# A change to a kernel

A Trainium2 kernel in raw Bass. Each change is traced through the code before it is run; then its result is given, and at the end why.

## The inputs

From the reference program:

~~~python
kernel_name = 'mk_decoder_postln_d4_seqx_r8_cb5e9e'
~~~

The reference program's inputs, by name, type and shape:

~~~text
x: float32 [32, 128, 128]
ctx_768: float32 [32, 77, 96]
mask_BxS_bf1: bool [32, 128]
mask_BxS2_bf1: bool [32, 77]
L0_attn_W_Q: float32 [32, 128, 32]
L0_attn_W_K: float32 [32, 128, 32]
L0_attn_W_V: float32 [256, 128, 1]
L0_attn_W_O: float32 [256, 1, 128]
L0_attn_b_Q: float32 [32, 32]
L0_attn_b_K: float32 [32, 32]
L0_attn_b_V: float32 [256, 1]
L0_attn_virtual_k: float32 [16, 32, 32]
L0_attn_virtual_v: float32 [16, 256, 1]
L0_xattn_Wq: float32 [128, 512]
L0_xattn_Wk: float32 [96, 512]
L0_xattn_Wv: float32 [96, 512]
L0_xattn_Wo: float32 [512, 128]
L0_xattn_bo: float32 [128]
L0_ffn_norm_scale: float32 [128]
L0_ffn_gate_w: float32 [128, 8]
L0_ffn_gate_b: float32 [8]
L0_ffn_mlp1_w: float32 [8, 128, 512]
L0_ffn_mlp1_b: float32 [8, 512]
L0_ffn_mlp2_w: float32 [8, 256, 128]
L0_ffn_mlp2_b: float32 [8, 128]
L1_attn_Wq: float32 [128, 128]
L1_attn_bq: float32 [128]
L1_attn_Wk: float32 [128, 128]
L1_attn_bk: float32 [128]
L1_attn_Wv: float32 [128, 128]
L1_attn_bv: float32 [128]
L1_attn_Wo: float32 [128, 128]
L1_attn_bo: float32 [128]
L1_xattn_w_q: float32 [128, 128]
L1_xattn_b_q: float32 [128]
L1_xattn_w_k: float32 [96, 128]
L1_xattn_b_k: float32 [128]
L1_xattn_w_v: float32 [96, 128]
L1_xattn_b_v: float32 [128]
L1_xattn_w_o: float32 [128, 128]
L1_xattn_b_o: float32 [128]
L1_ffn_router_w: float32 [128, 8]
L1_ffn_w1: float32 [8, 128, 128]
L1_ffn_w2: float32 [8, 128, 128]
L1_ffn_shared_gate_up: float32 [128, 256]
L1_ffn_shared_down: float32 [128, 128]
L1_ffn_shared_gate_w: float32 [128, 1]
L2_attn_Wq: float32 [128, 1024]
L2_attn_Wk: float32 [128, 1024]
L2_attn_Wv: float32 [128, 1024]
L2_attn_Wg: float32 [128, 1024]
L2_attn_bg: float32 [1024]
L2_attn_Wo: float32 [1024, 128]
L2_attn_ln1_w: float32 [128]
L2_attn_ln1_b: float32 [128]
L2_attn_ln2_w: float32 [128]
L2_attn_ln2_b: float32 [128]
L2_attn_W1: float32 [128, 512]
L2_attn_b1: float32 [512]
L2_attn_W2: float32 [512, 128]
L2_attn_b2: float32 [128]
L2_xattn_Wq: float32 [128, 128]
L2_xattn_Wk: float32 [96, 128]
L2_xattn_Wv: float32 [96, 128]
L2_xattn_W_film_in: float32 [128, 256]
L2_xattn_b_film_in: float32 [256]
L2_xattn_W_film_out: float32 [128, 256]
L2_xattn_b_film_out: float32 [256]
L2_xattn_g_norm_in: float32 [128]
L2_xattn_b_norm_in: float32 [128]
L2_xattn_g_norm_out: float32 [128]
L2_xattn_b_norm_out: float32 [128]
L2_xattn_g_ffn: float32 [128]
L2_xattn_b_ffn: float32 [128]
L2_xattn_W1: float32 [128, 512]
L2_xattn_b1: float32 [512]
L2_xattn_W2: float32 [512, 128]
L2_xattn_b2: float32 [128]
L2_xattn_log_dt: float32 [128]
L2_xattn_A_re: float32 [128, 64]
L2_xattn_A_im: float32 [128, 64]
L2_xattn_C_re: float32 [128, 64]
L2_xattn_C_im: float32 [128, 64]
L2_xattn_D_skip: float32 [128]
L2_xattn_mod_gate: float32 []
L2_ffn_Wg: float32 [128, 8]
L2_ffn_W1: float32 [8, 128, 512]
L2_ffn_b1: float32 [8, 512]
L2_ffn_W2: float32 [8, 512, 128]
L2_ffn_b2: float32 [8, 128]
L3_attn_Wq: float32 [128, 128]
L3_attn_bq: float32 [128]
L3_attn_Wk: float32 [128, 128]
L3_attn_bk: float32 [128]
L3_attn_Wv: float32 [128, 128]
L3_attn_bv: float32 [128]
L3_xattn_Wq: float32 [128, 128]
L3_xattn_bq: float32 [128]
L3_xattn_Wk: float32 [128, 96]
L3_xattn_bk: float32 [128]
L3_xattn_Wv: float32 [128, 96]
L3_xattn_bv: float32 [128]
L3_xattn_Wo: float32 [128, 128]
L3_xattn_bo: float32 [128]
L3_ffn_scale: float32 [128]
L3_ffn_centroids: float32 [8, 128]
L3_ffn_up_w: float32 [8, 128, 512]
L3_ffn_down_w: float32 [8, 256, 128]
~~~

## The kernel

This version passes the check below. Parts that the changes do not touch are left out, as marked.

~~~python
import math
from collections import namedtuple
from contextlib import ExitStack, contextmanager
import concourse.bass as bass
from concourse import mybir
ACT = mybir.ActivationFunctionType
ALU = mybir.AluOpType
AXX = mybir.AxisListType.X
F32 = mybir.dt.float32
U8 = mybir.dt.uint8
BF16 = mybir.dt.bfloat16
B_ALL = 32
# ... lines 13 to 41 left out
def pe_transpose4(nc, tiles, bank, ident):
    for j, t in enumerate(tiles):
        ins = nc.tensor.transpose(bank[:, j * P:(j + 1) * P], t, ident)
# ... lines 45 to 48 left out
        ins = nc.vector.bn_stats(st[:, b, :], src[:, b, :])
# ... lines 50 to 52 left out
        ins = nc.vector.bn_aggr(mv[:, b, :], st[:, b, :])
    ins.then_inc(s.ln_var, 1)
def dve_ln_apply(nc, dve, E, s, k, src, dst, scale=None, shift=None):
# ... lines 56 to 60 left out
        ins = nc.vector.tensor_scalar(dst[:, b, :], src[:, b, :], mv[:, b, 0:1], rstd[:, b:b + 1],
                                      ALU.subtract, ALU.mult)
# ... lines 63 to 65 left out
        ins = nc.vector.tensor_tensor(dst, dst, bc(scale.unsqueeze(1), [P, GB, P]), ALU.mult)
        ins.then_inc(s.ln_core, 1)
        dve.wait_ge(s.ln_core, 2 * k + 2)
        ins = nc.vector.tensor_tensor(dst, dst, bc(shift.unsqueeze(1), [P, GB, P]), ALU.add)
    return ins
def dve_layernorm(nc, dve, E, s, k, src, dst, scale=None, shift=None):
# ... lines 72 to 88 left out
        ins = nc.vector.tensor_scalar(dst[:, b, :], src[:, b, :], mv[:, b, 0:1], rstd[:, b:b + 1], ALU.subtract, ALU.mult)
# ... lines 90 to 104 left out
    E.x_all = t("x_res", [P, B_ALL, P]); E.ctx_all = t("ctx_T", [DC, B_ALL, L])
    E.vmask_all = t("vmask8", [P, B_ALL, L], U8); E.tmask_all = t("tmask8", [P, B_ALL], U8)
    E.act_warm = t("act_warm", [P, 1])
    E.ln_stats = [t(f"ln_stats{i}", [P, GB, 6]) for i in range(8)]
    E.ln_mv = [t(f"ln_mv{i}", [P, GB, 2]) for i in range(8)]
    E.ln_std = [t(f"ln_std{i}", [P, GB]) for i in range(8)]
    E.ln_rstd = [t(f"ln_rstd{i}", [P, GB]) for i in range(8)]
    E.ps = ctx.enter_context(nc.psum_tensor("banks", [P, 8, 512], F32))
    def scratch(c):
        return lambda n, s: c.enter_context(nc.sbuf_tensor(f"{n}_{nc.next_id()}", s, F32))
    E.scratch = scratch
def l0_attn(nc, E):
    W, PS = E.w, E.ps
    NB = B_ALL
    H, D, DV, VK = 32, 32, 8, 16
# ... lines 120 to 122 left out
    NJ = H * D // P
# ... lines 124 to 135 left out
    with sublayer(nc, "cst vkc one xt_ps xt kq_ps raw flip0 flip1 cosm sinm rot v_ps v s_ps mx sub_a sub ex pt_ps pt z_ps shuf lnz rz zt o_ps res" + LN) as (s, ctx):
# ... lines 137 to 175 left out
        with nc.Block() as block:
            @block.tensor
            def _(pe):
                def produce(item, p):
                    bank = ring(item, p)
                    ring_free(pe, item, p)
                    if item == "X":
                        for b in range(PB):
                            ins = nc.tensor.transpose(bank[:, b * P:(b + 1) * P], E.x[:, p * PB + b, :], E.ident)
                        ins.then_inc(s.xt_ps, 1)
                    elif item == "V":
                        for b in range(PB):
                            ins = nc.tensor.matmul(bank[:, b * 256:(b + 1) * 256], XT[:, p % 2, b * P:(b + 1) * P], W.wv, start=True, stop=True)
# ... lines 189 to 216 left out
                def weights_T(n, c):
# ... lines 218 to 221 left out
                    for q in range(3):
                        ins = nc.tensor.transpose(ring(item, n)[:, q * P:(q + 1) * P], SM[:, n % 3, 3 * c + q, :], E.ident)
# ... lines 224 to 355 left out
            def _(dve):
                nc.vector.tensor_copy(MASK[:], bc(E.causal.unsqueeze(1), [P, 2, K]))
                nc.vector.tensor_copy(IDB[:], E.ident).then_inc(s.cst, 1)
# ... lines 359 to 425 left out
def l0_xattn(nc, E, prefetch=()):
    W, PS = E.w, E.ps
    H, D = 8, 64
    NJ = H * D // P
# ... lines 430 to 433 left out
    with sublayer(nc, "xt_ps xt u_ps ua ud vz pz rb s_ps mx sub ex sm rz nm pt_ps pt zt_ps zt o_ps res w_ld" + LN) as (s, ctx):
        sb = E.scratch(ctx)
        QT = sb("QT", [P, NJ, NB * P]); KT = sb("KT", [P, NJ, NB, 2, L]); VA = sb("VA", [P, NB, H * D])
# ... lines 437 to 441 left out
        def unit_out(u):
# ... lines 443 to 446 left out
            if kind == "v":
                return [(VA[0:L, a, :], PS[0:L, u % 4, :])]
# ... lines 449 to 454 left out
        with nc.Block() as block:
# ... lines 456 to 462 left out
            def _(pe):
                for g in range(NG):
                    pe_transpose4(nc, [E.x[:, g * GB + b, :] for b in range(GB)], PS[:, 4 + g, :], E.ident).then_inc(s.xt_ps, 1)
                for u, (kind, a, j) in enumerate(proj):
# ... lines 467 to 471 left out
                    elif kind == "v":
                        nc.tensor.matmul(PS[0:L, u % 4, :], E.ctxT[:, a, :], W.wv, start=True, stop=True).then_inc(s.u_ps, 1)
# ... lines 474 to 486 left out
                def transposes(t):
                    pe.wait_ge(s.nm, t + 1)
                    for a in range(2):
# ... lines 490 to 492 left out
                        for h in range(4):
                            ins = nc.tensor.transpose(PS[0:L, 4 + a, h * P:(h + 1) * P], SM[:, t % 3, 4 * a + h, :], E.ident)
                        ins.then_inc(s.pt_ps, 1)
                def mix(t):
                    if t >= 1:
                        pe.wait_ge(s.zt, t)
                    for a in range(2):
                        pe.wait_ge(s.pt, 2 * t + a + 1)
                        for h in range(4 * a, 4 * a + 4):
                            ins = nc.tensor.matmul(PS[h % 2 * D:(h % 2 + 1) * D, 6, h // 2 * P:(h // 2 + 1) * P], VA[:, t, h * D:(h + 1) * D],
# ... lines 503 to 554 left out
            def _(pool):
                nc.gpsimd.memset(VA[:], 0.0).then_inc(s.vz, 1)
# ... lines 557 to 605 left out
def moe(nc, E, kind, prefetch=(), store=None):
    W, PS = E.w, E.ps
# ... lines 608 to 642 left out
    with sublayer(nc, "rm_stats rm_var rm_m2 rm_ms rm_std rm_rstd tn two xt_ps xt cn cn_ps cn_row lg_ps lg lgz m8 m8m rep sel sub ex "
# ... lines 644 to 656 left out
        CN = sb("CN", [P, NE]); CNR = sb("CNR", [P, NE]); HALF = sb("HALF", [P, P]) if kind == "gated" else None
# ... lines 658 to 664 left out
        def side_free(pe, item):
# ... lines 666 to 673 left out
            elif before == "C":
# ... lines 675 to 679 left out
        with nc.Block() as block:
            @block.tensor
            def _(pe):
                def turn(gp):
                    for g in (2 * gp, 2 * gp + 1):
# ... lines 685 to 688 left out
                        pe_transpose4(nc, src, side(f"T{g}"), E.ident).then_inc(s.xt_ps, 1)
                def logits(gp):
# ... lines 691 to 696 left out
                    if kind == "gated" and gp == 0:
                        pe.wait_ge(s.cn, 1)
                        side_free(pe, "C0")
                        nc.tensor.matmul(side("C0")[:, 0:NE], HALF[:], CN[:], start=True, stop=True).then_inc(s.cn_ps, 1)
# ... lines 701 to 762 left out
                def spread_weights(gp):
                    pe.wait_ge(s.wt, gp + 1)
                    for g in (2 * gp, 2 * gp + 1):
                        side_free(pe, f"W{g}")
                        for b in range(GB):
                            ins = nc.tensor.transpose(side(f"W{g}")[0:NE, b * P:(b + 1) * P], WT[:, g * GB + b, :], E.ident)
# ... lines 769 to 970 left out
            def _(dve):
# ... lines 972 to 1118 left out
                if kind == "gated":
                    nc.vector.memset(HALF[:], -0.5)
# ... lines 1121 to 1182 left out
def routed(nc, E, kind, rows, results, prefetch=(), store=None):
    W, PS = E.w, E.ps
# ... lines 1185 to 1204 left out
    with sublayer(nc, "rm_stats rm_var rm_m2 rm_ms rm_std rm_rstd src xt_ps xt cn cn_ps cn_row lg_ps lg m8 m8m rep sel sub ex selx den rden wt "
# ... lines 1206 to 1220 left out
        CN = sb("CN", [P, NE]); CNR = sb("CNR", [P, NE]); HALF = sb("HALF", [P, P]) if kind == "gated" else None
# ... lines 1222 to 1263 left out
        with nc.Block() as block:
            @block.tensor
            def _(pe):
                def turn(gp):
                    for g in (2 * gp, 2 * gp + 1):
# ... lines 1269 to 1273 left out
                        pe_transpose4(nc, src, turn_bank(g), E.ident).then_inc(s.xt_ps, 1)
# ... lines 1275 to 1292 left out
                def spread(gp):
                    pe.wait_ge(s.wt, gp + 1)
                    for g in (2 * gp, 2 * gp + 1):
                        if g >= 1:
                            pe.wait_ge(s.wtt, g)
                        for b in range(GB):
                            ins = nc.tensor.transpose(PS[0:NE, 6, b * P:(b + 1) * P], WT[:, gp % 2, (g % 2) * GB + b, :], E.ident)
# ... lines 1300 to 1308 left out
                def turn_rows(j):
# ... lines 1310 to 1312 left out
                    nc.tensor.transpose(turned(j), XR[:, j % LD, 0:P], E.ident).then_inc(s.t_ps, 1)
# ... lines 1314 to 1333 left out
                if kind == "gated":
                    pe.wait_ge(s.cn, 1)
                    nc.tensor.matmul(PS[:, 5, 0:NE], HALF[:], CN[:], start=True, stop=True).then_inc(s.cn_ps, 1)
# ... lines 1337 to 1361 left out
            def _(sp):
# ... lines 1363 to 1367 left out
                for j in range(NT):
# ... lines 1369 to 1373 left out
                    sp.dma_start(XR[:, j % LD, :], rows[bass.ds(at[j % HELD], P), :]).then_inc(loads[j % LD], 16)
# ... lines 1375 to 1512 left out
            def _(pool):
                def move(gp):
# ... lines 1515 to 1520 left out
                    for i in range(PB):
                        t = gp * PB + i
                        for k in range(K):
                            nc.gpsimd.indirect_dma_start(out=rows, out_offset=bass.IndirectOffsetOnAxis(ap=IDX[:, k, t:t + 1], axis=0),
# ... lines 1525 to 1556 left out
            def _(dve):
# ... lines 1558 to 1777 left out
                if kind == "gated":
                    nc.vector.memset(HALF[:], -0.5)
# ... lines 1780 to 1836 left out
    E.moved_before = MOVED + 16 * K * NB
    E.stored_before = [n + 16 * len(range(o, NT, ST)) for o, n in enumerate(SENT)]
# ... lines 1839 to 1842 left out
def l1_attn(nc, E):
    W, PS = E.w, E.ps
    H, D = 16, 8
# ... lines 1846 to 1848 left out
    with sublayer(nc, "xt_ps xt q_ps k_ps v_ps mq rq kb mk eq ek qf kf v one kv_ps ks kvd n_ps den rz zn zt_ps zt o_ps rb res nb" + LN) as (s, ctx):
# ... lines 1850 to 1857 left out
        with nc.Block() as block:
            @block.tensor
            def _(pe):
                def turn(g):
                    if g >= 3:
                        pe.wait_ge(s.zt, g - 2)
                    pe_transpose4(nc, [E.x[:, g * GB + b, :] for b in range(GB)], bank_xt, E.ident).then_inc(s.xt_ps, 1)
                def project_in(g):
# ... lines 1866 to 1878 left out
                    for b in range(GB):
                        ins = nc.tensor.matmul(bank_v[:, b * P:(b + 1) * P], x[:, b * P:(b + 1) * P], W.wv, start=True, stop=True)
# ... lines 1881 to 1891 left out
                def turn_back(g):
                    pe.wait_ge(s.zn, g + 1)
                    pe.wait_ge(s.xt, min(g + 3, NG))
                    pe_transpose4(nc, [ZN[:, g % 2, b, :] for b in range(GB)], bank_xt, E.ident).then_inc(s.zt_ps, 1)
# ... lines 1896 to 2032 left out
def xattn16(nc, E, prefetch=()):
    W, PS = E.w, E.ps
    NB = B_ALL
    NG = NB // GB
    H, D = 16, 8
# ... lines 2038 to 2041 left out
    with sublayer(nc, "xt_ps xt k_ps k kd v_ps v one q_ps q s_ps mx sub ex sm rz nm pt_ps pt z_ps zt o_ps rb res w_ld" + LN) as (s, ctx):
# ... lines 2043 to 2070 left out
        with nc.Block() as block:
            @block.tensor
            def _(pe):
                def unit(g, u):
# ... lines 2075 to 2077 left out
                    if kind == "X":
                        pe_transpose4(nc, [E.x[:, g * GB + b, :] for b in range(GB)], bank, E.ident).then_inc(s.xt_ps, 1)
# ... lines 2080 to 2082 left out
                    elif kind == "V":
                        for b in range(GB):
                            ins = nc.tensor.matmul(bank[0:L, b * P:(b + 1) * P], E.ctxT[:, g * GB + b, :], W.wv, start=True, stop=True)
# ... lines 2086 to 2100 left out
                def weights_T(t, a):
# ... lines 2102 to 2105 left out
                    for c in range(4):
                        ins = nc.tensor.transpose(bank_of("T", k)[0:L, c * P:(c + 1) * P], SM[:, t % 3, 4 * c + a, :], E.ident)
# ... lines 2108 to 2264 left out
def gla(nc, E):
    W, PS = E.w, E.ps
    NG = B_ALL // GB
    D, C, NJ = 64, 64, 8
    HD = 2 * NJ * D
    HALF = NJ * D
# ... lines 2271 to 2274 left out
                     ("ss", c + 2), ("O", c), ("r", c + 2), ("DF", c + 1), ("V", c + 2), ("n", c + 2), ("SC", c + 1), ("OUT", c), ("rt", c + 2)):
            if 0 <= t < B_ALL:
                ORDER.append((n, t))
        for n, lead in (("st", 3), ("ap", 2), ("X", 1)):
            if (c + 2 + lead) % GB == 0 and 0 < (c + 2 + lead) // GB < NG:
                ORDER.append((n, (c + 2 + lead) // GB))
    UNITS = [u for u in ORDER if u[0].isupper()]
    POS = {u: k for k, u in enumerate(UNITS)}
    with sublayer(nc, "pair st var lnv rs nm xn xt gb u eg lg lm sq1 sq2 c1 c2 ss1 ss2 ssm lss rn n1 n2 va exs kqd rt dece dec t1 t2 qdt at s1 "
                      "o1 ot res") as (s, ctx):
        sb = E.scratch(ctx)
        ST = sb("ST", [P, GB, 6]); MV = sb("MV", [P, GB, 2]); LV = sb("LV", [P, GB]); RS = sb("RS", [P, GB]); NM = sb("NM", [P, GB])
        XN = sb("XN", [P, GB, P]); XT = sb("XT", [P, 2, GT])
        LA = sb("LA", [P, 2, HD]); T1 = sb("T1", [P, 2, HD]); T2 = sb("T2", [P, 2, HD]); VA = sb("VA", [P, 2, HD])
        SQ = sb("SQ", [P, 2, HD]); SS = sb("SS", [P, 2, 2, 2 * NJ]); RN = sb("RN", [P, 2, 2, 2 * NJ])
        LM = sb("LM", [P, 2, 2 * NJ]); EX = sb("EX", [P, HD]); KQ = sb("KQ", [P, HD])
        RT = sb("RT", [P, 2 * NJ, C]); DEC = sb("DEC", [P, 2 * NJ, C])
        T1T = sb("T1T", [P, NJ, P]); T2T = sb("T2T", [P, NJ, P])
        AT = sb("AT", [P, 2, NJ, C]); QDT = sb("QDT", [P, NJ, C]); S1 = sb("S1", [P, NJ, D]); OT = sb("OT", [P, NJ, P])
        def rows(k):
            return slice(C * k, C * (k + 1))
        def cols(o):
            return slice(HALF * o, HALF * (o + 1))
        def by_half(x):
            return x.rearrange("p (j o d) -> p o j d", o=2, d=D)
        def pair(u):
            k = POS[u]
            return PS[:, 2 * (k % 4):2 * (k % 4) + 2, :].rearrange("p a n -> p (a n)")
        def ready(eng, u):
            eng.wait_ge(s.pair, POS[u] + 1)
        def freed(eng, n, t):
            if n == "X":
                eng.wait_ge(s.xt, t + 1)
            elif n == "G":
                eng.wait_ge(s.gb, t + 1)
            elif n == "K1":
                eng.wait_ge(s.c1, t + 1)
            elif n == "K2":
                eng.wait_ge(s.c2, t + 1)
            elif n == "V":
                eng.wait_ge(s.va, t + 1)
            elif n == "T1":
                eng.wait_ge(s.t1, t + 1)
            elif n == "T2":
                eng.wait_ge(s.t2, t + 1)
            elif n == "ES":
                eng.wait_ge(s.exs, t + 1)
            elif n == "DF":
                eng.wait_ge(s.dece, t + 1)
            elif n == "SC":
                eng.wait_ge(s.at, t + 1)
            elif n == "QS":
                eng.wait_ge(s.qdt, t + 1)
                eng.wait_ge(s.s1, t + 1)
            elif n == "O":
                eng.wait_ge(s.ot, t + 1)
            else:
                eng.wait_ge(s.res, t + 1)
        with nc.Block() as block:
            @block.tensor
            def _(pe):
                for k, (n, t) in enumerate(UNITS):
                    if k >= 4:
                        freed(pe, *UNITS[k - 4])
                    pr = pair((n, t))
                    if n in ("G", "K1", "K2", "V"):
                        if n == "G" and t % GB == 0:
                            pe.wait_ge(s.xt, t // GB + 1)
                        at = (t % GB) * P
                        x = XT[:, (t // GB) % 2, at:at + P]
                        chunk = [x[:, 0:C], x[:, C:P]]
                    if n == "X":
                        pe.wait_ge(s.xn, t + 1)
                        ins = pe_transpose4(nc, [XN[:, b, :] for b in range(GB)], pr, E.ident)
                    elif n == "G":
                        for o in range(2):
                            ins = nc.tensor.matmul(pr[:, cols(o)], x, W.wg[:, cols(o)], start=True, stop=True)
                    elif n in ("K1", "K2"):
                        kc = 0 if n == "K1" else 1
                        for o in range(2):
# ... lines 2355 to 2363 stand in the diff
                        for j in range(NJ):
                            ins = nc.tensor.transpose(pr[:, j * P:(j + 1) * P], src[:, j * P:(j + 1) * P], E.ident)
                    elif n in ("ES", "DF"):
                        if n == "ES":
                            pe.wait_ge(s.lg, t + 1)
                            m, v = E.gla_sum, LA[:, t % 2]
# ... lines 2370 to 2378 stand in the diff
                        for j in range(NJ):
                            for o in range(2):
                                for key, query, b in ((T1T, T2T, o), (T2T, T1T, 1 - o)):
                                    ins = nc.tensor.matmul(pr[rows(b), HALF * o + C * j:HALF * o + C * (j + 1)],
                                                           key[rows(o), j, rows(b)], query[rows(o), j, rows(b)], start=True, stop=True)
                    elif n == "QS":
                        pe.wait_ge(s.kqd, t + 1)
# ... lines 2386 to 2394 stand in the diff
                        pe.wait_ge(s.qdt, t + 1)
                        pe.wait_ge(s.s1, t + 1)
                        for j in range(NJ):
                            for k_ in (1, 0):
                                for o in range(2):
                                    at = HALF * o + D * j
                                    ins = nc.tensor.matmul(pr[rows(o), HALF * k_ + C * j:HALF * k_ + C * (j + 1)], VA[rows(k_ ^ o), t % 2, at:at + D],
                                                           AT[rows(k_ ^ o), o, j, :], start=k_ == 0 or j == 0, stop=k_ == 0)
                        ins.then_inc(s.o1, 1)
# ... lines 2404 to 2410 stand in the diff
                        for j in range(NJ):
                            ins = nc.tensor.matmul(pr[:, 0:P], OT[:, j, :], W.wo[:, j, :], start=j == 0, stop=j == NJ - 1)
                    ins.then_inc(s.pair, 1)
            @block.scalar
            def _(act):
                nc.scalar.preload_act_table_set(EXP_LN)
                for n, t in ORDER:
                    p = t % 2
                    if n.isupper():
                        pr = pair((n, t))
                    if n == "ap":
                        act.wait_ge(s.var, t + 1)
                        nc.scalar.activation(LV[:], MV[:, :, 1], ACT.Ln, bias=E.eps5[:]).then_inc(s.lnv, 1)
                        act.wait_ge(s.lnv, t + 1)
                        nc.scalar.activation(RS[:], LV[:], ACT.Exp, scale=-0.5).then_inc(s.rs, 1)
                        act.wait_ge(s.nm, t + 1)
                        if t:
                            ready(act, ("X", t - 1))
                        for b in range(GB):
                            ins = nc.scalar.activation(XN[:, b, :], E.x[:, t * GB + b, :], ACT.Identity, bias=NM[:, b:b + 1], scale=RS[:, b:b + 1])
                        ins.then_inc(s.xn, 1)
                    elif n == "X":
                        ready(act, (n, t))
                        if t >= 2:
                            ready(act, ("V", GB * (t - 1) - 1))
                        nc.scalar.activation(XT[:, p], pr[:, 0:GT], ACT.Identity, bias=W.ln1b, scale=W.ln1w).then_inc(s.xt, 1)
                    elif n == "QS":
                        ready(act, (n, t))
                        if t:
                            ready(act, ("O", t - 1))
                        nc.scalar.copy(QDT[:].rearrange("p j c -> p (j c)"), pr[:, 0:HALF]).then_inc(s.qdt, 1)
                    elif n == "K1":
                        ready(act, (n, t))
                        if t:
                            act.wait_ge(s.ss1, t)
                        nc.scalar.activation(SQ[:, 0], pr, ACT.Square).then_inc(s.sq1, 1)
                    elif n == "K2":
                        ready(act, (n, t))
                        if t:
                            act.wait_ge(s.ss2, t)
                        nc.scalar.activation(SQ[:, 1], pr, ACT.Square).then_inc(s.sq2, 1)
                    elif n == "T1":
                        ready(act, (n, t))
                        if t:
                            ready(act, ("SC", t - 1))
                        nc.scalar.copy(T1T[:].rearrange("p j q -> p (j q)"), pr).then_inc(s.t1, 1)
                    elif n == "T2":
                        ready(act, (n, t))
                        if t:
                            ready(act, ("SC", t - 1))
                        nc.scalar.copy(T2T[:].rearrange("p j q -> p (j q)"), pr).then_inc(s.t2, 1)
                    elif n == "e":
                        act.wait_ge(s.u, t + 1)
                        nc.scalar.activation(LA[:, p], LA[:, p], ACT.Exp, scale=-1.0).then_inc(s.eg, 1)
                    elif n == "l":
                        act.wait_ge(s.eg, t + 1)
                        nc.scalar.activation(LA[:, p], LA[:, p], ACT.Ln, bias=E.one[:]).then_inc(s.lg, 1)
                    elif n == "ss":
                        act.wait_ge(s.ssm, t + 1)
                        nc.scalar.activation(SS[:, p], SS[:, p], ACT.Ln, scale=2.0 ** 40).then_inc(s.lss, 1)
                    elif n == "r":
                        act.wait_ge(s.lss, t + 1)
                        if t >= 2:
                            act.wait_ge(s.n2, t - 1)
                        nc.scalar.activation(RN[:, p], SS[:, p], ACT.Exp, scale=-0.5, bias=E.ln2_20[:]).then_inc(s.rn, 1)
                    elif n == "V":
                        ready(act, (n, t))
                        if t >= 2:
                            ready(act, ("O", t - 2))
                        nc.scalar.copy(VA[:, p], pr).then_inc(s.va, 1)
                    elif n == "ES":
                        ready(act, (n, t))
                        if t:
                            act.wait_ge(s.kqd, t)
                        nc.scalar.activation(EX[:], pr, ACT.Exp).then_inc(s.exs, 1)
                    elif n == "DF":
                        ready(act, (n, t))
                        if t:
                            act.wait_ge(s.at, t)
                        nc.scalar.activation(DEC[:].rearrange("p h c -> p (h c)"), pr, ACT.Exp).then_inc(s.dece, 1)
            @block.gpsimd
            def _(pool):
                for n, t in ORDER:
# ... lines 2494 to 2497 left out
                    elif n == "ES":
# ... lines 2499 to 2502 left out
                        nc.gpsimd.tensor_tensor(KQ[:].rearrange("p (o j d) -> p o j d", o=2, d=D), by_half(T1[:, p]),
                                                EX[:].rearrange("p (o j d) -> p o j d", o=2, d=D), ALU.mult).then_inc(s.kqd, 1)
                    elif n == "DF":
                        pool.wait_ge(s.dece, t + 1)
                        nc.gpsimd.tensor_tensor(DEC[:], DEC[:], bc(E.gla_tril.unsqueeze(1), [P, 2 * NJ, C]), ALU.mult).then_inc(s.dec, 1)
# ... lines 2508 to 2515 left out
                    elif n == "rt":
# ... lines 2517 to 2519 left out
                        nc.gpsimd.tensor_tensor(RT[:], bc(LM[:, p].unsqueeze(2), [P, 2 * NJ, C]), bc(E.gla_upto.unsqueeze(1), [P, 2 * NJ, C]),
                                                ALU.mult).then_inc(s.rt, 1)
            @block.vector
            def _(dve):
                for n, t in ORDER:
                    p = t % 2
                    if n.isupper():
                        pr = pair((n, t))
# ... lines 2528 to 2539 left out
                    elif n == "G":
# ... lines 2541 to 2544 left out
                        nc.vector.tensor_tensor(LA[:, p], pr, W.bg, ALU.add).then_inc(s.gb, 1)
                        dve.wait_ge(s.gb, t + 1)
                        nc.vector.tensor_scalar(LA[:, p], LA[:, p], CLIP, None, ALU.max).then_inc(s.u, 1)
                    elif n == "QS":
# ... lines 2549 to 2551 left out
                        nc.vector.tensor_copy(S1[:].rearrange("p j e -> p (j e)"), pr[:, HALF:2 * HALF]).then_inc(s.s1, 1)
                    elif n == "K1":
# ... lines 2554 to 2558 left out
                        nc.vector.tensor_copy(by_half(T1[:, p]), pr.rearrange("p (o j d) -> p o j d", o=2, d=D)).then_inc(s.c1, 1)
                        nc.vector.tensor_reduce(SS[:, p, 0, :], SQ[:, 0].rearrange("p (h d) -> p h d", d=D), AXX, ALU.add).then_inc(s.ss1, 1)
                    elif n == "K2":
# ... lines 2562 to 2564 left out
                        nc.vector.tensor_copy(by_half(T2[:, p]), pr.rearrange("p (o j d) -> p o j d", o=2, d=D)).then_inc(s.c2, 1)
# ... lines 2566 to 2569 left out
                    elif n == "O":
# ... lines 2571 to 2573 left out
                        nc.vector.tensor_copy(OT[:].rearrange("p j (k c) -> p k j c", k=2), pr.rearrange("p (k j c) -> p k j c", k=2, c=C)).then_inc(s.ot, 1)
# ... lines 2575 to 2579 left out
                    elif n == "SC":
# ... lines 2581 to 2584 left out
                        nc.vector.tensor_tensor(AT[:].rearrange("p o j c -> p (o j c)"), pr, DEC[:].rearrange("p h c -> p (h c)"), ALU.mult).then_inc(s.at, 1)
                    elif n == "OUT":
                        ready(dve, (n, t))
                        nc.vector.tensor_tensor(E.r_all[:, t, :], pr[:, 0:P], E.x[:, t, :], ALU.add).then_inc(s.res, 1)
# ... lines 2589 to 2594 left out
def l2_tail(nc, E, A, M, u_dram, fo_dram):
    PS = E.ps
    NG = B_ALL // GB
    H, D, TOP = 4, 32, 32
# ... lines 2599 to 2603 left out
    for i in range(-2, NG + 1):
        if 0 <= i + 2 < NG:
            units += [("TX", i + 2)] + [("H", NH * (i + 2) + j) for j in range(NH)] + [("Y", i + 2)]
        if 0 <= i - 1 < NG:
            units += [("A", i - 1), ("C", i - 1)] + [("F", GB * (i - 1) + b) for b in range(GB)]
# ... lines 2609 to 2613 left out
    with sublayer(nc, "st_a var_a ln_a rs_a nm_a xn st_o var_o ln_o rs_o nm_o ex_ st_i var_i ln_i rs_i nm_i xi "
# ... lines 2615 to 2634 left out
        def freed(eng, n, t):
# ... lines 2636 to 2651 left out
            elif n == "C":
# ... lines 2653 to 2655 left out
        with nc.Block() as block:
# ... lines 2657 to 2667 left out
            def _(pe):
# ... lines 2669 to 2673 left out
                def film(g):
                    o = begin("A", g)
                    pe.wait_ge(s.aw, g + 1)
                    for b in range(GB):
                        for h in range(H):
                            ins = nc.tensor.matmul(o[0:L, b * P:(b + 1) * P], EX[:, g % 2, h, b, :], E.ident, start=h == 0, stop=h == H - 1)
                    ins.then_inc(s.a_ps, 1)
                    o = begin("C", g)
# ... lines 2682 to 2692 left out
                def attend(g):
                    o = begin("TE", g)
                    pe.wait_ge(s.ex_, g + 1)
                    pe_transpose4(nc, [E.x[:, g * GB + b, :] for b in range(GB)], o, E.ident).then_inc(s.te, 1)
# ... lines 2697 to 2699 left out
                    for b in range(GB):
                        ins = nc.tensor.matmul(o[0:L, b * P:(b + 1) * P], E.ctxT[:, g * GB + b, :], M.wv, start=True, stop=True)
# ... lines 2702 to 2718 left out
                def turn(g):
                    o = begin("TX", g)
                    pe.wait_ge(s.xn, g + 1)
                    pe_transpose4(nc, [XN[:, b, :] for b in range(GB)], o, E.ident).then_inc(s.tx, 1)
# ... lines 2723 to 2743 left out
            def _(act):
# ... lines 2745 to 2756 left out
                for i in range(-3, NG + 1):
# ... lines 2758 to 2776 left out
                    if 0 <= i - 1 < NG:
# ... lines 2778 to 2785 left out
                        nc.scalar.copy(CT[:], bank("C", g)).then_inc(s.ct, 1)
# ... lines 2787 to 2940 left out
def s4d_kernel(nc, E, k_dram, prefetch=()):
    W, PS = E.w, E.ps
    NA, NJ = 8, 16
# ... lines 2944 to 3093 left out
def s4d_conv(nc, E, k_dram, u_dram, prefetch):
# ... lines 3095 to 3098 left out
    with sublayer(nc, "u0 u1 u2 u3 t0 t1 t2 ur_ps ur yt_ps yt y_ps y w_ld") as (s, ctx):
# ... lines 3100 to 3110 left out
        with nc.Block() as block:
# ... lines 3112 to 3126 left out
            def _(pe):
                def back(c):
# ... lines 3129 to 3131 left out
                    pe_transpose4(nc, [YT[:, c % 2, q, :] for q in range(4)], y_bank(c), E.ident).then_inc(s.y_ps, 1)
# ... lines 3133 to 3166 left out
def l2_close(nc, E, fo_dram, prefetch):
    W, PS = E.w, E.ps
# ... lines 3169 to 3176 left out
    with sublayer(nc, "in0 in1 in2 fb m1 m2 st_a var_a ln_a rs_a nm_a xn tx xt h_ps hid y_ps rb xb res st_o var_o ln_o rs_o nm_o po g1 g2 "
# ... lines 3178 to 3185 left out
        with nc.Block() as block:
# ... lines 3187 to 3196 left out
            def _(pe):
# ... lines 3198 to 3206 left out
                for g in range(NG):
                    o = begin("TX", g)
                    pe.wait_ge(s.xn, g + 1)
                    pe_transpose4(nc, [XN[:, b, :] for b in range(GB)], o, E.ident).then_inc(s.tx, 1)
# ... lines 3211 to 3343 left out
def l3_attn(nc, E):
    W, PS = E.w, E.ps
    NG = B_ALL // GB
    AW = P + 1
    with sublayer(nc, "xt_ps xt q_ps q k_ps k v_ps v one s_ps mx sub ex pt_ps pt z_ps rz res" + LN) as (s, ctx):
        sb = E.scratch(ctx)
        XT = sb("XT", [P, 2, GT]); QT = sb("QT", [P, 2, GT]); KT = sb("KT", [P, 2, GT]); VA = sb("VA", [P, 3, GB, AW])
# ... lines 3351 to 3353 left out
        with nc.Block() as block:
            @block.tensor
            def _(pe):
# ... lines 3357 to 3365 left out
                def turn(g):
                    if g:
                        pe.wait_ge(s.xt, g)
                    pe_transpose4(nc, [E.x[:, g * GB + b, :] for b in range(GB)], bank_x, E.ident).then_inc(s.xt_ps, 1)
                def turn_weights(g):
# ... lines 3371 to 3373 left out
                    pe_transpose4(nc, [SM[:, g % 2, b, :] for b in range(GB)], bank_t, E.ident).then_inc(s.pt_ps, 1)
                def project(g):
# ... lines 3376 to 3385 left out
                    for b in range(GB):
                        ins = nc.tensor.matmul(bank_v[:, b * P:(b + 1) * P], x[:, b * P:(b + 1) * P], W.wv, start=True, stop=True)
                    ins.then_inc(s.v_ps, 1)
                def mix(g):
# ... lines 3390 to 3393 left out
                    for b in range(GB):
                        ins = nc.tensor.matmul(zs[:, b // 2, b % 2, :], PT[:, g % 2, b, :], VA[:, g % 3, b, :], start=True, stop=True)
# ... lines 3396 to 3436 left out
            def _(pool):
                nc.gpsimd.memset(VA[:, :, :, P:AW], 1.0).then_inc(s.one, 1)
            @block.vector
            def _(dve):
                def values(g):
# ... lines 3442 to 3446 left out
                    nc.vector.tensor_tensor(VA[:, g % 3, :, 0:P], bank_v.rearrange("p (b d) -> p b d", b=GB),
# ... lines 3448 to 3496 left out
def decoder(nc, dram, out):
    with ExitStack() as top:
        E = Environment()
        E.weights = {}
        alloc_common(nc, top, E)
        E.moved = top.enter_context(nc.semaphore("moved"))
        E.stored = [top.enter_context(nc.semaphore(f"stored{o}")) for o in range(4)]
        E.moved_before, E.stored_before = 0, [0] * 4
# ... lines 3505 to 3516 left out
        def place(layers, at, end=REGION, own=None, own_keys=()):
# ... lines 3518 to 3547 left out
        E.ident, E.ones_row, E.eps5, E.eps6, E.one = c["ident"], c["ones_row"], c["eps5"], c["eps6"], c["one"]
        E.ln2_20, E.headmask, E.flip, E.mask4 = c["ln2_20"], c["headmask"], c["flip"], c["mask4"]
        E.before, E.ebase, E.tileno, E.part, E.rowno = c["before"], c["ebase"], c["tileno"], c["part"], c["rowno"]
        c, later = consts(top, "a_")
        E.blockmask = c["blockmask"]
        E.gla_sum, E.gla_after, E.gla_upto, E.gla_tril = c["gla_sum"], c["gla_after"], c["gla_upto"], c["gla_tril"]
# ... lines 3554 to 3558 left out
        def chunk(i):
# ... lines 3560 to 3563 left out
        with ExitStack() as first:
# ... lines 3565 to 3569 left out
            with ExitStack() as pre:
                c, mine = consts(pre, "k_")
# ... lines 3572 to 3584 left out
        def chunks(name, *stages):
            with ExitStack() as bufs:
                E.r = bufs.enter_context(nc.sbuf_tensor("r_" + name, [P, NB, P], F32))
                E.xt = bufs.enter_context(nc.sbuf_tensor("xt_" + name, [P, NB * P], F32))
                for i in range(PASSES):
                    at = chunk(i)
# ... lines 3591 to 3595 left out
        nothing = lambda i: {}
        chunks("a", ("l0_xattn", l0_xattn, lambda i: {"prefetch": (list(l1_cross) if i == 0 else []) + clean[i::PASSES]}))
        run("l0_ffn", l0_ffn, rows=sorted_rows, results=expert_results)
# ... lines 3599 to 3601 left out
        E.r_all = region[:, RESID:RESID + B_ALL * P].rearrange("p (b d) -> p b d", b=B_ALL)
        run("l2_attn", gla)
        l2_tail(nc, E, E.weights["l2_attn"], E.weights["l2_mix"], u_dram, fo_dram)
        E.y_all = region[:, REGION - B_ALL * P:REGION].rearrange("p (b d) -> p b d", b=B_ALL)
# ... lines 3606 to 3608 left out
        run("l2_ffn", l2_ffn, rows=sorted_rows, results=expert_results, prefetch=place(["l3_attn", "l3_xattn"], REGION - B_ALL * P))
        run("l3_attn", l3_attn)
        run("l3_xattn", l3_xattn, prefetch=place(["l3_ffn"], 0, 10542))
        run("l3_ffn", l3_ffn, store=out, rows=sorted_rows, results=expert_results)
def layout(i):
    import numpy as np
    col = lambda v: v.reshape(-1, 1)
    row = lambda v: v.reshape(1, -1)
# ... lines 3617 to 3638 left out
    put("l0_attn", **l0, wv=g("W_V")[:, :, 0].T[:, perm], bv=rep(g("b_V").reshape(-1)[perm]), wo=wo.reshape(4, P, P).transpose(1, 0, 2),
        vk=vk.reshape(P, 8, 16), vv=vv.reshape(P, 4, P))
    g = lambda n: i["L0_xattn_" + n]
    put("l0_xattn", wq=g("Wq"), wk=g("Wk"), wv=g("Wv"), wo=split(g("Wo")), bo=rep(g("bo")))
# ... lines 3643 to 3648 left out
    put("l1_attn", wq=g("Wq").T, wk=g("Wk").T, wv=g("Wv").T, wo=g("Wo").T, bq=col(g("bq")), bk=rep(g("bk")), bv=rep(g("bv")), bo=rep(g("bo")))
    g = lambda n: i["L1_xattn_" + n]
    put("l1_xattn", wq=g("w_q"), wk=g("w_k"), wv=g("w_v"), wo=g("w_o"), bq=col(g("b_q")), bk=col(g("b_k")), bv=rep(g("b_v")), bo=rep(g("b_o")))
# ... lines 3652 to 3656 left out
    put("l2_attn", wq=halves(g("Wq")), wk=halves(g("Wk")), wv=halves(g("Wv")), wg=halves(g("Wg")), bg=rep(halves(g("bg"))), wo=split(g("Wo")),
# ... lines 3658 to 3660 left out
    put("l2_mix", wq=g("Wq"), wk=g("Wk"), wv=g("Wv"), wf=np.concatenate([g("W_film_in"), g("W_film_out")], 1),
# ... lines 3662 to 3672 left out
    put("l3_attn", wq=g("Wq").T, wk=g("Wk").T, wv=g("Wv").T, bq=col(g("bq")), bk=col(g("bk")), bv=rep(g("bv")))
    g = lambda n: i["L3_xattn_" + n]
    put("l3_xattn", wq=g("Wq").T, wk=g("Wk").T, wv=g("Wv").T, wo=g("Wo").T, bq=col(g("bq")), bk=col(g("bk")), bv=rep(g("bv")), bo=rep(g("bo")))
# ... lines 3676 to 3707 left out
    same = p // 64 == q // 64
# ... lines 3709 to 3728 left out
~~~

## The check

Each version is built for the chip and then run in the instruction-level simulator with its race detector on. The run must end, and the outputs must be finite and agree with the reference within bounds. A version can fail by a data race, a semaphore race, a deadlock, NaN or inf, wrong values, a read of memory that it has not written, or a refusal by the build. The simulator fills memory that was never written with NaN and refuses most reads of bytes that still belong to an earlier tile.

## Change 1, to the kernel above

~~~diff
--- before.py
+++ after.py
@@ -2355,9 +2355,9 @@
                             for w, k_ in ((W.wk, kc), (W.wq, 1 - kc)):
                                 ins = nc.tensor.matmul(pr[rows(k_ ^ o), cols(o)], chunk[k_], w[:, cols(o)], start=True, stop=True)
                     elif n == "V":
-                        nc.tensor.matmul(pr[:, cols(0)], x, W.wv[:, cols(0)], start=True, stop=True)
-                        for k_ in range(2):
-                            ins = nc.tensor.matmul(pr[rows(1 - k_), cols(1)], chunk[k_], W.wv[:, cols(1)], start=True, stop=True)
+                        for o in range(2):
+                            for k_ in range(2):
+                                ins = nc.tensor.matmul(pr[rows(k_ ^ o), cols(o)], chunk[k_], W.wv[:, cols(o)], start=True, stop=True)
                     elif n in ("T1", "T2"):
                         pe.wait_ge(s.n1 if n == "T1" else s.n2, t + 1)
                         src = (T1 if n == "T1" else T2)[:, t % 2]
@@ -2370,9 +2370,9 @@
                         else:
                             pe.wait_ge(s.rt, t + 1)
                             m, v = E.gla_after, RT[:].rearrange("p h c -> p (h c)")
-                        nc.tensor.matmul(pr[:, cols(0)], m, v[:, cols(0)], start=True, stop=True)
-                        for k_ in range(2):
-                            ins = nc.tensor.matmul(pr[rows(1 - k_), cols(1)], m[:, rows(k_)], v[:, cols(1)], start=True, stop=True)
+                        for o in range(2):
+                            for k_ in range(2):
+                                ins = nc.tensor.matmul(pr[rows(k_ ^ o), cols(o)], m[rows(k_), rows(k_)], v[rows(k_), cols(o)], start=True, stop=True)
                     elif n == "SC":
                         pe.wait_ge(s.t1, t + 1)
                         pe.wait_ge(s.t2, t + 1)
@@ -2386,9 +2386,9 @@
                         pe.wait_ge(s.va, t + 1)
                         for j in range(NJ):
                             for o in range(2):
-                                at = HALF * o + D * j
-                                nc.tensor.matmul(pr[rows(o), C * j:C * (j + 1)], KQ[rows(1 - o), at:at + D], E.ident[rows(1 - o), rows(1 - o)], start=True, stop=True)
-                                ins = nc.tensor.matmul(pr[rows(o), HALF + D * j:HALF + D * (j + 1)], KQ[rows(o), at:at + D], VA[rows(o), t % 2, at:at + D],
+                                at, r = HALF * o + D * j, o ^ (j % 2)
+                                nc.tensor.matmul(pr[rows(r), C * j:C * (j + 1)], KQ[rows(1 - o), at:at + D], E.ident[rows(1 - o), rows(1 - o)], start=True, stop=True)
+                                ins = nc.tensor.matmul(pr[rows(r), HALF + D * j:HALF + D * (j + 1)], KQ[rows(o), at:at + D], VA[rows(o), t % 2, at:at + D],
                                                        start=True, stop=True)
                     elif n == "O":
                         pe.wait_ge(s.at, t + 1)
@@ -2404,7 +2404,8 @@
                         pe.wait_ge(s.o1, t + 1)
                         for j in range(NJ):
                             for o in range(2):
-                                ins = nc.tensor.matmul(pr[rows(o), HALF + C * j:HALF + C * (j + 1)], S1[rows(o), j, :], QDT[rows(o), j, :],
+                                r = o ^ (j % 2)
+                                ins = nc.tensor.matmul(pr[rows(o), HALF + C * j:HALF + C * (j + 1)], S1[rows(r), j, :], QDT[rows(r), j, :],
                                                        start=False, stop=j == NJ - 1)
                     else:
                         pe.wait_ge(s.ot, t + 1)
~~~

### Trace

1. The hunks in order.
 - V: a full 128-row product for `cols(0)` plus two products of 64 output rows each for `cols(1)` becomes four products over `o`, `k_`. Touches `XT`, `W.wv`, the V bank pair.
 - ES/DF: the contraction over 128 partitions becomes four products over 64 partitions each. Touches `E.gla_sum`/`E.gla_after`, `LA`/`RT`, two banks.
 - QS: the output rows become `rows(r)` with `r = o ^ (j % 2)`. Touches `KQ`, `VA`, `E.ident`, two banks, later `QDT` and `S1`.
 - O, second pass: `S1` and `QDT` are read at `rows(r)`; the output stays `rows(o)`, bank 1 of its pair.
 - No semaphore, buffer or shape is added.

2. V, values. `rows(k) = slice(64k, 64k+64)` and `cols(o) = slice(512o, 512o+512)`. For `o=0`, `k_=0` puts `chunk[0] = x[:, 0:64]` on rows 0-63 and `k_=1` puts `chunk[1]` on rows 64-127. That is what the full `x` product wrote. For `o=1`, `rows(k_ ^ 1)` equals the old `rows(1 - k_)`. Each output is 512 fp32, one bank. Every product has `start=True`, nothing accumulates, and each covers two whole quadrants, so no clear reaches another product's pending sum. The contraction is still 128 partitions, so no row tiles arise. The last product, `o=1, k_=1`, carries `s.pair`; matmuls complete in program order. Closed.

3. ES, values. Question: may the cross-chunk terms of `m` be dropped? The old product summed over all 128 tokens; the new one sums only over `rows(k_)`. The operand `v = LA[:, t % 2]` is filled from G, where `nc.tensor.matmul(pr[:, cols(o)], x, ...)` keeps tokens in natural order for both halves, so chunk `k_` sits on `rows(k_)`. The definition of `gla_sum` is left out apart from `same = p // 64 == q // 64`. Its use shows what it must hold: K1 puts keys of chunk 0 on `rows(o)` and queries of chunk 1 on `rows(1-o)`, and `KQ` multiplies them by `EX`. The key decay runs to the end of chunk 0 and the query decay runs from the start of chunk 1, so both sums lie inside one chunk. A block-diagonal `m` fits that, though its defining line is unseen.

4. DF, values. `DEC` scales scores in SC, where `key[rows(o), j, rows(b)]` meets a query of the same chunk. The exponent is a sum over `p` of `gla_after[p, s]` times `LM[p] * gla_upto[p, c]`, with `c` running over only 64 positions inside a chunk. A term from the other chunk would be wrong in the passing code, so `gla_after` is block diagonal too. Rows and columns written are the same as before. Values close.

5. ES/DF, legality and banks. `m[rows(k_), rows(k_)]` and `v[rows(k_), cols(o)]` start on the same partition, 0 or 64. The row tiles are 64 high. Bank `o` receives output rows `64*(k_ ^ o)` from row tile `k_`:
 - bank 0: rows 0-63 from tile 0, rows 64-127 from tile 1;
 - bank 1: rows 64-127 from tile 0, rows 0-63 from tile 1.
 Each bank x quadrant is written by one row tile only. The Trainium skill's PSUM page reports the collision between row tiles as measured for one bank x quadrant, while its quoted AWS text is stricter and names the whole bank. The unchanged QS code already writes different quadrants of one bank from different row tiles, so this shape alone is not the fault in a kernel that passes. Closed on that evidence.

6. QS, values. For `j=0`, `r=o`, as before. For `j=1, o=0`, `at = 64`, `r=1`: queries from `KQ[64:128, 64:128]` are transposed onto rows 64-127, columns 64-127 of bank 0, and the state `KQ[0:64, ...]` times `VA[0:64, ...]` lands on rows 64-127 of bank 1. For `o=1`, `r=0`. For every `j`, the two `r` values fill both halves, so `QDT` and `S1`, copied whole, hold no unwritten cell. In O, `r = o ^ (j % 2)` reads the same place back: `j=1, o=0` reads `S1[64:128, 1, :]` and `QDT[64:128, 1, :]`. `j=7` behaves like `j=1`. Values agree.

7. QS, which row tile writes which bank x quadrant. The first product's contraction is on `rows(1-o)` (row tile `1-o`), the second's on `rows(o)`. Before the change, bank 0 `rows(o)` always came from tile `1-o` and bank 1 `rows(o)` always from tile `o`: a fixed tile per bank half. After the change:
 - j=0, o=0: bank 0 rows 0-63 from tile 1; bank 1 rows 0-63 from tile 0.
 - j=0, o=1: bank 0 rows 64-127 from tile 0; bank 1 rows 64-127 from tile 1.
 - j=1, o=0 (r=1): bank 0 rows 64-127 from tile 1; bank 1 rows 64-127 from tile 0.
 - j=1, o=1 (r=0): bank 0 rows 0-63 from tile 0; bank 1 rows 0-63 from tile 1.
 Bank 0 rows 64-127 is thus written from tile 0 and, two matmuls later, from tile 1. The same alternation recurs to `j=7`.

8. Question: does anything order those writes? The only waits in the branch are `pe.wait_ge(s.kqd, t + 1)` and `pe.wait_ge(s.va, t + 1)`, both before the loop; `s.pair` is raised only after it. Queue order remains. The Trainium skill's TensorE page says products in different row groups run concurrently in the array, with starts about 4 ns apart, though they complete in order. The PSUM page states that different row tiles must not access one bank at the same time, that software must synchronise them, and that two TensorE writes from different row tiles of one tiling mode into one bank x quadrant raise the collision or silently give wrong sums. Disjoint columns do not help, since the collision is by bank x quadrant. With 64 columns each, the products are well above the one or two columns at which no error is raised. The suspicion stands.

9. O, the same question. The first pass writes bank `k_`, `rows(o)` from tile `k_ ^ o`: bank 1 `rows(o)` from tile `1-o`. Then `ins.then_inc(s.o1, 1)` and `pe.wait_ge(s.o1, t + 1)` separate it from the second pass, which used tile `o` on that same bank half. That wait sits exactly where the row tile changes. In the new second pass, bank 1 rows 0-63 is written from tile 0 at `j=0, o=0`, from tile 1 at `j=1, o=0`, and so on, with no wait per `j`. The fault repeats there. Accumulation bits are otherwise sound: `start=False` adds onto the first pass's sums.

10. SC for comparison: bank `o` is written only from `key[rows(o), ...]`, tile `o`, so it stays clean. The readers of QS and O still go through `s.pair`, and `freed` is unaffected.

11. Weighing. V and ES/DF keep their values, and QS/O keep consistent values by indexing. The first fault met is in QS at `j=0` to `j=1`: two row tiles write one PSUM bank x quadrant with only queue order between them. The fault in O comes after it. The forecast is a PSUM bank conflict reported as a data race; wrong values from the unseen masks are a distant second.

Verdict before the run: it fails with a data race (chance of passing: 11 in 100).

### Result

The version failed with a data race.

~~~text
PsumBankConflict: PSUM bank conflict (core 0): PE WRITE(banks) and the earlier PE WRITE(banks) both use PSUM bank 6, partitions 64-95, and nothing orders them: the earlier instruction is PE instruction #8026 and engine PE is only synchronized with PE instructions through #7985. PSUM collision: two Tensor Engine matmuls from different row tiles (stationary operands at SBUF partitions 0 and 64, tiling mode 64x64) write the same PSUM bank quadrant (partitions 64-127 and 64-127) without ordering. The PE array runs different row tiles of one tiling mode concurrently; on trn2 this is NRT error 1004 (PSUM_COLLISION) at 4 or more fp32 columns per matmul and silently wrong sums at 1-2 columns.
Prior Instruction I-26660 :  PE Matmult out=[dt.float32@banks_set+265216:[[4096, 64], [1, 64]]] in=[dt.float32@sb_c_ident_set:[[128, 64], [1, 64]], dt.float32@KQ_26534_set+512:[[1024, 64], [1, 64]]] start_tensor_calc=True stop_tensor_calc=True tile_size=(64, 64) tile_position=(0, 64) 
Current Instruction I-26662 :  PE Matmult out=[dt.float32@banks_set+265280:[[4096, 64], [1, 64]]] in=[dt.float32@sb_c_ident_set+8256:[[128, 64], [1, 64]], dt.float32@KQ_26534_set+65600:[[1024, 64], [1, 64]]] start_tensor_calc=True stop_tensor_calc=True tile_size=(64, 64) tile_position=(64, 64) 
~~~

## Trying a fix

Steps 7 and 8 found it: bank 6, the first bank of this pair, takes rows 64-127 in I-26660 from tile 0 (`j=0, o=1`), then in I-26662 from tile 64 (`j=1, o=0`), 64 columns each. Step 9 names the same slip in O.

~~~diff
--- before.py
+++ after.py
@@ -2282,5 +2282,5 @@
     POS = {u: k for k, u in enumerate(UNITS)}
     with sublayer(nc, "pair st var lnv rs nm xn xt gb u eg lg lm sq1 sq2 c1 c2 ss1 ss2 ssm lss rn n1 n2 va exs kqd rt dece dec t1 t2 qdt at s1 "
-                      "o1 ot res") as (s, ctx):
+                      "qh o1 ot res") as (s, ctx):
         sb = E.scratch(ctx)
         ST = sb("ST", [P, GB, 6]); MV = sb("MV", [P, GB, 2]); LV = sb("LV", [P, GB]); RS = sb("RS", [P, GB]); NM = sb("NM", [P, GB])
@@ -2385,5 +2385,8 @@
                         pe.wait_ge(s.kqd, t + 1)
                         pe.wait_ge(s.va, t + 1)
-                        for j in range(NJ):
+                        for j in (*range(0, NJ, 2), *range(1, NJ, 2)):
+                            if j == 1:
+                                ins.then_inc(s.qh, 1)
+                                pe.wait_ge(s.qh, t + 1)
                             for o in range(2):
                                 at, r = HALF * o + D * j, o ^ (j % 2)
@@ -2401,11 +2404,12 @@
                                     ins = nc.tensor.matmul(pr[rows(o), HALF * k_ + C * j:HALF * k_ + C * (j + 1)], VA[rows(k_ ^ o), t % 2, at:at + D],
                                                            AT[rows(k_ ^ o), o, j, :], start=k_ == 0 or j == 0, stop=k_ == 0)
-                        ins.then_inc(s.o1, 1)
-                        pe.wait_ge(s.o1, t + 1)
-                        for j in range(NJ):
+                        for j in (*range(1, NJ, 2), *range(0, NJ, 2)):
+                            if j == 0:
+                                ins.then_inc(s.o1, 1)
+                                pe.wait_ge(s.o1, t + 1)
                             for o in range(2):
                                 r = o ^ (j % 2)
                                 ins = nc.tensor.matmul(pr[rows(o), HALF + C * j:HALF + C * (j + 1)], S1[rows(r), j, :], QDT[rows(r), j, :],
-                                                       start=False, stop=j == NJ - 1)
+                                                       start=False, stop=j == NJ - 2)
                     else:
                         pe.wait_ge(s.ot, t + 1)
~~~

QS runs even `j`, waits on `qh`, then runs odd `j`, so each bank half changes row tile once, behind a wait. In O, odd `j` reads `rows(1 - o)`, the tile of the first pass, so it precedes the `o1` wait and even `j` follows it. The layout stays. Risks are one more semaphore, whose allocation is likely routine, and wrong values from the unseen masks, which steps 3 and 4 make unlikely. Chance of passing: 88 in 100.

The patched version passed the check.

The passing run confirms the cure: each change of row tile on a bank half now lies behind a wait, and the alternating layout and every product of the change stay. The reordering in O was never tested without the QS hunk, so it is not proven alone. QS gains the `qh` wait and reorders `j`; O reorders `j`, and its `o1` wait and stop flag move with that order. The patched version was not run on a chip.

## Why change 1 failed

The rule, from the PSUM page and the message: different row tiles of one tiling mode need ordering on one bank quadrant. Before the change, QS kept one row tile per bank half, and O changed tile only at the `o1` wait. The fault is real on a chip: at 64 columns per matmul, page and message both give error 1004. The page's AWS quote forbids the whole bank; the pass does not settle that.

The trace in hindsight. The forecast before the first run was right. Step 7 decided it, by listing the row tile per bank half; step 8 showed that only queue order stood between those writes.

One wording is false: step 5's "The unchanged QS code". The change edits QS; the evidence is QS before the change, where bank 0 takes rows 0-63 from tile 1 and rows 64-127 from tile 0.

Steps 3 and 4 inferred block-diagonal masks from how the masks are used, since their defining lines are left out. The patched version keeps those products and passes, so the values are within bounds. Step 9's second fault in O has no run of its own; the patched version reorders `j` there around the `o1` wait.

To carry over. When a change moves the output or the operands of a matmul that contracts over fewer than 128 partitions, or reorders such matmuls, list the row tile writing each PSUM bank quadrant. Wherever that tile changes between matmuls of one tiling mode, check that the later write is ordered after the earlier one's completion; queue order alone is not enough.
